# A change to a kernel

A Trainium2 kernel in raw Bass. Each change is traced through the code before it is run; then its result is given, and at the end why.

## The inputs

The reference program's inputs, by name, type and shape:

~~~text
L0_attn_x: float32 [4, 1024, 128]
L0_attn_w_down_q: float32 [64, 128]
L0_attn_w_down_kv: float32 [64, 128]
L0_attn_w_up_q: float32 [1024, 64]
L0_attn_w_up_k: float32 [1024, 64]
L0_attn_w_up_v: float32 [1024, 64]
L0_attn_w_out: float32 [128, 1024]
L0_attn_ln_scale: float32 [128]
L0_attn_ln_bias: float32 [128]
L0_ffn_router_kernel_DE: float32 [128, 8]
L0_ffn_kernel_gating_EDF: float32 [8, 128, 256]
L0_ffn_kernel_up_EDF: float32 [8, 128, 256]
L0_ffn_kernel_down_EFD: float32 [8, 256, 128]
~~~

## The kernel

This version passes the check below. Parts that the changes do not touch are left out, as marked.

~~~python
from contextlib import ExitStack
from itertools import count
import numpy as np
import concourse.bass as bass
from concourse import mybir
F32 = mybir.dt.float32
F32R = mybir.dt.float32r
F16 = mybir.dt.float16
BF16 = mybir.dt.bfloat16
U32 = mybir.dt.uint32
ALU = mybir.AluOpType
ACT = mybir.ActivationFunctionType
AX = mybir.AxisListType.X
P = 128
B, S, D = 4, 1024, 128
H, DH = 16, 64
# ... lines 17 to 21 left out
TILES = S // P
HALF = 512
CHUNKS = S // HALF
PAIRS = H // 2
STEPS = 16
FT = F // P
VW = 130
VLO = VW - DH
WBLOCKS = 5
GROUPS = PAIRS * B
LAST = GROUPS - 1
EXPERT_UNITS = CHUNKS * E
TURNS = EXPERT_UNITS * FT
ROUTE_TURNS = (22, 24, 25, 26, 27, 28, 29, 29)
SPLIT_LAG = 2
DOWN_LAG = 4
HALF_TILES = HALF // P
ROUTE = 17
PROJ = ((1, 0), (1, 1), (0, 0), (0, 1))
SCANS = 2 * TILES
SCORE_BANKS, JOB_BANKS = 3, 3
KEY_TILES = 2 * STEPS
LAG = 3
PROJ_STEPS = (0, 2, 4, 6)
# ... lines 46 to 72 stand in the diff
        if g and s == attn_steps(g)[c]:
            jobs.append((3, ("attn", g - 1, c)))
        if g and s == out_steps(g)[c]:
            jobs.append((3, ("out", g - 1, c)))
    if g % B == 0 and s in (W_TURN_STEP, MIX_STEP):
# ... lines 78 to 87 stand in the diff
FIRST_SIDES = [k for k in range(JOB_BANKS) if k != BANK_OF[("turn", LAST, 1)]]
def low_parts_done(step):
    own = POOL_STEPS if step % STEPS in POOL_STEPS else DVE_STEPS
    return own is POOL_STEPS, len(own) * (step // STEPS) + own.index(step % STEPS) + 1
def program(nc, x, w_pairs, w_out, w_down, ln_scale, ln_bias, router, w_gate, w_up, w_dn,
            rope_cos, rope_sin, identity, expert_rows, expert_ids, out):
    with ExitStack() as ctx:
        def sb(name, shape, dt=F32, where=ctx):
            return where.enter_context(nc.sbuf_tensor(name, shape, dt))
        def sem(name):
            return ctx.enter_context(nc.semaphore(name))
        psum = ctx.enter_context(nc.psum_tensor("psum", [P, 8, HALF], F32))
        score_ps = [psum[:, i] for i in range(SCORE_BANKS)]
        bank = [psum[:, SCORE_BANKS + i] for i in range(JOB_BANKS)]
# ... lines 102 to 109 left out
        first_ps = [bank[k] for k in FIRST_SIDES]
# ... lines 111 to 120 left out
        oacc = sb("oacc", [D, B, S])
# ... lines 122 to 125 left out
        o_now = sb("o_now", [D, S])
# ... lines 127 to 131 left out
        with ExitStack() as phase:
            def sb1(name, shape, dt=F32):
                return sb(name, shape, dt, phase)
            cos_sb = sb1("cos_sb", [P, S])
            sin_sb = sb1("sin_sb", [P, S])
            c_both = [[sb1(f"c_both{i}{b}", [P, S], F16) for b in range(B)] for i in range(2)]
# ... lines 138 to 141 left out
            t_sin = [sb1(f"t_sin{i}", [P, HALF]) for i in range(2)]
            t_swapped = [sb1(f"t_swapped{i}", [P, HALF]) for i in range(2)]
            rot = [sb1(f"rot{i}", [P, S]) for i in range(2)]
            qk_hi = [[sb1(f"qk_hi{p}{i}", [P, S], F16) for i in range(2)] for p in range(2)]
            qk_lo = [[sb1(f"qk_lo{p}{i}", [P, S], F16) for i in range(2)] for p in range(2)]
            q_both, k_twice = [[], []], [[], []]
            for i in range(2):
                for h in range(2):
                    q_both[i].append(sb1(f"q_both{i}{h}", [P, S], F16))
                    k_twice[i].append(sb1(f"k_twice{i}{h}", [P, S], F16))
# ... lines 152 to 156 left out
            q_max = [sb1(f"q_max{h}", [DH + 1, S], F16) for h in range(2)]
            k_ones = [sb1(f"k_ones{h}", [DH + 1, S], F16) for h in range(2)]
            max_all = [sb1(f"max_all{h}", [P, TILES]) for h in range(2)]
            max_turned = [sb1(f"max_turned{h}", [TILES, P], F16) for h in range(2)]
            probs = [sb1(f"probs{i}", [P, 2, HALF]) for i in range(4)]
            probs_lo = [sb1(f"probs_lo{i}", [P, 2, HALF], F16) for i in range(4)]
            o_rden = [sb1(f"o_rden{i}", [P, 4]) for i in range(2)]
            attn = sb1("attn", [P, TILES, P])
            o_part = [sb1(f"o_part{c}", [D, HALF]) for c in range(CHUNKS)]
            aT_hi = sb1("aT_hi", [P, S], F16)
            aT_lo = sb1("aT_lo", [P, S], F16)
            wo_raw = sb1("wo_raw", [P, D])
            wo_hi = sb1("wo_hi", [P, D], F16)
# ... lines 170 to 176 stand in the diff
            n_front = [probs[0][:].rearrange("p a (t d) -> p (a t) d", d=D), attn[:]]
            hT = probs[1][:].rearrange("p a n -> p (a n)")
            c_hi = probs[2][:].rearrange("p a n -> p (a n)").bitcast(F16)[:, 0:S]
            c_lo = probs[3][:].rearrange("p a n -> p (a n)").bitcast(F16)[:, 0:S]
            var_y = sb1("var_y", [P, B * TILES])
            rstd_y = sb1("rstd_y", [P, B * TILES])
            sdev_y = sb1("sdev_y", [P, B * TILES])
            shift_y = sb1("shift_y", [P, B * TILES])
        stage = [raw_two[:, k % 2 * E * F:(k % 2 + 1) * E * F] for k in range(3)]
        router_sb = sb("router_sb", [D, E])
# ... lines 187 to 215 left out
        zT = sb("zT", [D, S])
        zT_hi = sb("zT_hi", [D, S], F32R)
        zT_lo = sb("zT_lo", [D, S], F32R)
# ... lines 219 to 226 left out
        wT = sb("wT", [2 * E, S], F32R)
        act_sb = [sb(f"act_sb{i}", [P, HALF]) for i in range(2)]
        wrow_sb = [sb(f"wrow_sb{i}", [P, HALF]) for i in range(2)]
        actw_sb = [sb(f"actw_sb{i}", [P, HALF]) for i in range(2)]
        fuse = [sb(f"fuse{i}", [P, HALF]) for i in range(4)]
        f_hi = [sb(f"f_hi{i}", [P, HALF], F32R) for i in range(4)]
        f_lo = [sb(f"f_lo{i}", [P, HALF], F32R) for i in range(4)]
        dT = sb("dT", [D, HALF])
        consts_in, tables_in, eps_set, fills_done = sem("consts_in"), sem("tables_in"), sem("eps_set"), sem("fills_done")
        x_in = [sem(f"x_in{b}") for b in range(B)]
        x_first, x_rest = sem("x_first"), sem("x_rest")
        ln_stats, ln_moments, ln_sdev, ln_rstd = sem("ln_stats"), sem("ln_moments"), sem("ln_sdev"), sem("ln_rstd")
        ln_steps, y_sdev, ln_y_inverse = sem("ln_steps"), sem("y_sdev"), sem("ln_y_inverse")
        n_turned, h_done = sem("n_turned"), sem("h_done")
        c_ready, c_hi_done, c_lo_done, c_in = sem("c_ready"), sem("c_hi_done"), sem("c_lo_done"), sem("c_in")
        shift_done, n_ready = sem("shift_done"), [sem(f"n_ready{b}") for b in range(B)]
        rows_ready, cv_hi_done, cv_done = sem("rows_ready"), sem("cv_hi_done"), sem("cv_done")
        raw_in, w_hi_done, w_done = sem("raw_in"), sem("w_hi_done"), sem("w_done")
        wo_in, w_turned_ready, wv_done, mix_ready = sem("wo_in"), sem("w_turned_ready"), sem("wv_done"), sem("mix_ready")
        wo_hi_done, wo_done = sem("wo_hi_done"), sem("wo_done")
        proj_ready, proj_taken = sem("proj_ready"), sem("proj_taken")
        swap_in = [sem("swap_in0"), sem("swap_in1")]
        diff_ready, base_ready, ahead_done, scan_done = (
            sem("diff_ready"), sem("base_ready"), sem("ahead_done"), sem("scan_done"))
        turn_ready, turn_taken, k_diff_done = sem("turn_ready"), sem("turn_taken"), sem("k_diff_done")
        out_ready, attn_taken, aT_hi_done = sem("out_ready"), sem("attn_taken"), sem("aT_hi_done")
# ... lines 253 to 259 stand in the diff
        lo_dve, lo_pool = sem("lo_dve"), sem("lo_pool")
        pv_done, o_recip, o_done = sem("pv_done"), sem("o_recip"), sem("o_done")
        o_moved, o_turned, y_done, res_done, x1_done = (
            sem("o_moved"), sem("o_turned"), sem("y_done"), sem("res_done"), sem("x1_done"))
        econsts_in, rows_loaded, rows_done = sem("econsts_in"), sem("rows_loaded"), sem("rows_done")
        stage_in = [sem(f"stage_in{i}") for i in range(3)]
        stage_hi, stage_lo, down_lo = sem("stage_hi"), sem("stage_lo"), sem("down_lo")
        st_done, mv_done, dev_done, inv_done = (
            [sem(f"{name}{k}") for k in range(3)] for name in ("st_done", "mv_done", "dev_done", "inv_done"))
        n1_done, z_done, nf_done = sem("n1_done"), sem("z_done"), sem("nf_done")
        z_turned, z_copied, z_hi_done, z_lo_done = sem("z_turned"), sem("z_copied"), sem("z_hi_done"), sem("z_lo_done")
        logits_ready, route_dve, route_act = sem("logits_ready"), sem("route_dve"), sem("route_act")
        w_turned, wT_done = sem("w_turned"), sem("wT_done")
        gate_ready, wrow_ready, up_ready, down_done = (
            sem("gate_ready"), sem("wrow_ready"), sem("up_ready"), sem("down_done"))
        act_done, wrow_done, actw_done = sem("act_done"), sem("wrow_done"), sem("actw_done")
        fuse_done, f_hi_done, f_lo_done = sem("fuse_done"), sem("f_hi_done"), sem("f_lo_done")
        dT_done, d_turned, d_taken, result_done, stored = (
            sem("dT_done"), sem("d_turned"), sem("d_taken"), sem("result_done"), sem("stored"))
# ... lines 279 to 281 left out
        FRONT_TILES = [slice(0, TILES), slice(TILES, B * TILES)]
# ... lines 283 to 291 left out
        def _(sp):
            sp.dma_start(batch_of(x_front, 0), in_dram(x, 0)).then_inc(x_in[0], 16)
            for dst, src in first_consts:
                sp.dma_start(dst[:], src).then_inc(consts_in, 16)
            def load_blocks(pair):
                sp.dma_start(w_raw[:], w_pairs[bass.ds(pair, 1)].rearrange("a p c n -> p (a c) n")).then_inc(raw_in, 16)
            def load_output(pair):
                sp.dma_start(wo_raw[:], w_out[bass.ds(pair, 1)].rearrange("a p n -> (a p) n")).then_inc(wo_in, 16)
            load_blocks(0)
            load_output(0)
            for dst, src in tables:
                sp.dma_start(dst[:], src).then_inc(tables_in, 16)
            for b in range(1, B):
                sp.dma_start(batch_of(x_front, b), in_dram(x, b)).then_inc(x_in[b], 16)
            def put_latents(b):
                for part, (src, done) in enumerate(((c_hi, c_hi_done), (c_lo, c_lo_done))):
                    sp.wait_ge(done, b + 1)
                    for i in range(2):
                        sp.dma_start(c_both[i][b][part * DH:(part + 1) * DH, :],
                                     src[i * DH:(i + 1) * DH, :]).then_inc(c_in, 16)
            def swap_rows(n, j):
                sp.wait_ge(proj_taken, 4 * n + (j + 1))
                if n or j >= 2:
                    sp.wait_ge(rope_sum, 4 * n + (j - 1))
                for odd in range(2):
# ... lines 317 to 328 stand in the diff
                sp.wait_ge(qk_lo_done, 2 * n + 2)
                if n >= 2:
                    sp.wait_ge(scores_ready, KEY_TILES * (n - 1))
                put(q_both[par][h][0:DH, :], qk_hi[par][0], h, both_in[h])
                put(k_twice[par][h][0:DH, :], qk_hi[par][1], h, both_in[h])
                put(k_twice[par][h][DH:P, :], qk_hi[par][1], h, both_in[h])
                put(q_both[par][h][DH:P, :], qk_lo[par][0], h, both_in[h])
            def put_score(n, h):
                if n:
                    sp.wait_ge(scores_ready, n * KEY_TILES - (KEY_TILES // 2) * (1 - h))
                put(q_max[h][0:DH, :], qk_hi[n % 2][0], h, score_in[h])
                put(k_ones[h][0:DH, :], qk_lo[n % 2][1], h, score_in[h])
            def put_rows(n, h):
                sp.wait_ge(turn_taken, 2 * n + (h + 1))
                sp.dma_start(q_max[h][DH:DH + 1, :], max_turned[h][:]).then_inc(rows_put[h], 16)
            put_latents(0)
            for j in range(4):
# ... lines 346 to 361 stand in the diff
            for n in range(2):
                sp.dma_start(stage[n], experts[n][0]).then_inc(stage_in[n], 16)
            for g in range(LAST):
                if g:
                    put_score(g, 1)
                if g < LAST - 1:
                    swap_rows(g + 2, 0)
                if g:
                    put_rows(g, 1)
                put_both(g + 1, 0)
                if g < LAST - 1:
                    swap_rows(g + 2, 1)
                put_both(g + 1, 1)
                if g < LAST - 1:
                    swap_rows(g + 2, 2)
# ... lines 377 to 384 stand in the diff
                    sp.wait_ge(mix_ready, g // B + 1)
                    load_output(g // B + 1)
            put_score(LAST, 1)
            put_rows(LAST, 1)
            sp.wait_ge(pv_done, STEPS * LAST)
            sp.dma_start(batch_of(x_all, 0), in_dram(x, 0)).then_inc(x_first, 16)
            for dst, src in expert_consts:
                sp.dma_start(dst[:], src).then_inc(econsts_in, 16)
            sp.wait_ge(stage_lo, 1)
            sp.dma_start(stage[2], experts[2][0]).then_inc(stage_in[2], 16)
            sp.wait_ge(scores_ready, KEY_TILES * LAST + KEY_TILES // 2 + 1)
            for b in range(1, B):
                sp.dma_start(batch_of(x_all, b), in_dram(x, b)).then_inc(x_rest, 16)
            sp.wait_ge(scores_ready, KEY_TILES * PAIRS * B)
            sp.dma_start(rows_in[:], expert_rows).then_inc(rows_loaded, 16)
            for b in range(B):
                sp.wait_ge(result_done, b + 1)
                sp.dma_start(in_dram(out, b), batch_of(x_all, b)).then_inc(stored, 16)
            sp.wait_ge(stored, 16 * B)
        @block.tensor
        def _(pe):
            def free(before):
                if before is None:
                    return
                kind, n, at = before
                if kind == "proj":
                    pe.wait_ge(proj_taken, 4 * n + (at + 1))
                elif kind == "diff":
                    pe.wait_ge(ahead_done, SCANS * n + (at + 1))
                elif kind == "base":
                    pe.wait_ge(scan_done, SCANS * n + (at + 1))
                elif kind == "turn":
                    pe.wait_ge(turn_taken, 2 * n + (at + 1))
                elif kind == "attn":
                    pe.wait_ge(attn_taken, 2 * n + (at + 1))
                elif kind == "out":
                    pe.wait_ge(out_copied, 2 * n + (at + 1))
                elif kind == "wturn":
                    pe.wait_ge(wv_done, n + 1)
                else:
                    pe.wait_ge(wo_done, n + 1)
            def project(n, j, bank):
                a, t = PROJ[j]
                if j == 0 and n % B == 0:
                    pe.wait_ge(w_done, n // B + 1)
                for w in (w_hi, w_lo):
                    mm = pe.matmul(bank, w[:, a, :], c_both[a][n % B][:, t * HALF:(t + 1) * HALF],
# ... lines 432 to 451 stand in the diff
                pe.transpose(bank[:, 0:P], w_raw[:, 4, :], ident[:]).then_inc(w_turned_ready, 1)
            def mix_output(pair, bank):
                pe.wait_ge(wv_done, pair + 1)
                pe.wait_ge(wo_in, 16 * pair + 16)
                pe.matmul(bank[:, 0:D], wv_turned[:], wo_raw[:], start=True, stop=True).then_inc(mix_ready, 1)
            def turn_attention(m, bank, c):
                pe.wait_ge(o_done, m * 4 + (3 + c))
                for t in range(HALF // P):
                    mm = pe.transpose(bank[:, t * P:(t + 1) * P], attn[:, c * (HALF // P) + t, :], ident[:])
                mm.then_inc(out_ready, 1)
            def project_out(m, bank, c):
# ... lines 463 to 465 left out
                for k, (w, a) in enumerate(((wo_hi, aT_hi), (wo_lo, aT_hi), (wo_hi, aT_lo))):
                    mm = pe.matmul(bank, w[:], a[:, c * HALF:(c + 1) * HALF], start=k == 0, stop=k == 2)
                mm.then_inc(out_ready, 1)
            def score(g, s, i, first):
                par, h, qh, kp = g % 2, s // 8, s % 8 // 4, s % 4
                tile = 2 * s + i
                at = tile % SCORE_BANKS
                if tile >= SCORE_BANKS:
                    pe.wait_ge(probs_done, g * KEY_TILES + (tile - SCORE_BANKS + 1))
                elif not first:
                    pe.wait_ge(probs_done, g * KEY_TILES - ((KEY_TILES - 1 - at) % SCORE_BANKS))
# ... lines 477 to 481 left out
                pe.matmul(score_ps[at], k_twice[par][h][:, k0:k0 + P],
                          q_both[par][h][:, qh * HALF:(qh + 1) * HALF], start=True, stop=False)
                mm = pe.matmul(score_ps[at], k_ones[h][:, k0:k0 + P],
                               q_max[h][:, qh * HALF:(qh + 1) * HALF], start=False, stop=True)
                mm.then_inc(scores_ready, 1)
            def values(g, s, i, first):
                t = s % STEPS
# ... lines 489 to 496 left out
                for q in range(4):
# ... lines 498 to 501 left out
                    pe.matmul(acc[:, 0:DH], high[:, q * P:(q + 1) * P, 1], v[:, VLO:VW], start=False, stop=False,
# ... lines 503 to 507 left out
            def run(job):
                kind, n, at = job
                dst = bank[BANK_OF[job]]
                free(BEFORE[job])
                if kind == "proj":
                    project(n, at, dst)
                elif kind in ("diff", "base"):
                    scan(kind, n, at, dst)
                elif kind == "turn":
                    turn_maxima(n, at, dst)
                elif kind == "attn":
                    turn_attention(n, dst, at)
                elif kind == "out":
                    project_out(n, dst, at)
                elif kind == "wturn":
# ... lines 523 to 525 left out
            def attend(g, beside=None):
                for s in range(STEPS):
                    jobs = jobs_in(g, s)
                    for k in range(4):
# ... lines 530 to 533 left out
                        for place, job in jobs:
                            if place == k:
                                run(job)
                    if beside:
                        beside(s)
            def turn_tokens(side, src, at, signal, banks=side_ps):
                for t in range(HALF_TILES):
                    mm = pe.transpose(banks[side][:, t * P:(t + 1) * P], src(at * HALF_TILES + t), ident[:])
# ... lines 542 to 561 left out
            def hidden(dst, w_hi, w_lo, e, ft, c):
                f0 = e * F + ft * P
                for k, (w, z) in enumerate(((w_hi, zT_hi), (w_lo, zT_hi), (w_hi, zT_lo))):
                    mm = pe.matmul(dst, w[:, f0:f0 + P], z[:, c * HALF:(c + 1) * HALF], start=k == 0, stop=k == 2)
# ... lines 566 to 578 left out
            def spread_weights(b, u, first):
# ... lines 580 to 584 left out
                pe.matmul(wrow_ps, rows_r[:, e * P:(e + 1) * P], wT[:, c * HALF:(c + 1) * HALF],
# ... lines 586 to 640 left out
            def first_input(s):
# ... lines 642 to 647 left out
                if s == INPUT_TURN:
                    pe.wait_ge(out_copied, 2 * LAST)
# ... lines 650 to 663 left out
            def latents(b):
# ... lines 665 to 667 left out
                for c in range(CHUNKS):
                    mm = pe.matmul(latent_ps[:, c, :], wd_sb[:], hT[:, c * HALF:(c + 1) * HALF], start=True, stop=True)
# ... lines 670 to 672 left out
                for t in range(TILES):
                    mm = pe.matmul(rows_ps[:, t * DH:(t + 1) * DH], hT[:, t * P:(t + 1) * P], wd_sb[:, DH:P],
                                   start=True, stop=True)
                mm.then_inc(rows_ready, 1)
            pe.wait_ge(consts_in, 16 * len(first_consts))
            turn_batch(0)
            latents(0)
            pe.wait_ge(c_in, 64)
            for job in FRONT_PROJ[0]:
                run(job)
            turn_batch(1)
            latents(1)
            for job in FRONT_SCANS[0]:
# ... lines 686 to 699 stand in the diff
            pe.wait_ge(c_in, 64 * B)
            pe.wait_ge(fills_done, FILLS)
            for g in range(LAST):
                attend(g)
            attend(LAST, first_input)
            for s in range(STEPS, STEPS + LAG):
                for i in range(2):
                    values(LAST, s - LAG, i, False)
            turn_routing(0)
            for c in range(CHUNKS):
                turn_attention(LAST, last_ps[c], c)
            for c in range(CHUNKS):
                project_out(LAST, last_ps[CHUNKS + c], c)
# ... lines 713 to 723 left out
        def _(act):
# ... lines 725 to 727 left out
            def part_heads(pair):
                act.wait_ge(w_turned_ready, pair + 1)
                src = bank[BANK_OF[("wturn", pair, 0)]]
                for h in range(2):
                    rows = slice(h * DH, (h + 1) * DH)
                    last = act.activation(wv_turned[rows, rows], src[rows, rows], ACT.Copy)
                last.then_inc(wv_done, 1)
            def split_output(pair):
                act.wait_ge(mix_ready, pair + 1)
                act.activation(wo_hi[:], bank[BANK_OF[("mix", pair, 0)]][:, 0:D], ACT.Copy).then_inc(wo_hi_done, 1)
# ... lines 738 to 743 left out
            def normalise_batch(b):
                act.wait_ge(shift_done, 1)
                act.wait_ge(n_turned, b - 1)
                for t in range(TILES):
                    at = b * TILES + t
                    last = act.activation(n_front[1 - b % 2][:, t, :], x_front[:, at, :], ACT.Identity, scale=rstd_y[:, at:at + 1],
                                          bias=shift_y[:, at:at + 1])
# ... lines 751 to 755 left out
                act.activation(hT, flat(turn_ps), ACT.Identity, scale=scale_sb[:], bias=bias_sb[:]).then_inc(h_done, 1)
            def split_latents(b):
                act.wait_ge(c_ready, b + 1)
                if b:
                    act.wait_ge(c_in, 64 * b)
                act.activation(c_hi, flat(latent_ps), ACT.Copy).then_inc(c_hi_done, 1)
            def split_rows(b):
                act.wait_ge(rows_ready, b + 1)
                act.activation(cv[b][:, :, 0:DH], rows_ps.rearrange("p (t d) -> p t d", d=DH), ACT.Copy).then_inc(cv_hi_done, 1)
            def split_rotated(n, j):
                a, t = PROJ[j]
# ... lines 767 to 774 stand in the diff
            def look_ahead(n, m):
                act.wait_ge(diff_ready, SCANS * n + (m + 1))
                if n or m >= 2:
                    act.wait_ge(scan_done, SCANS * n + (m - 1))
                act.activation(ahead[m % 2], bank[BANK_OF[("diff", n, m)]], ACT.Relu).then_inc(ahead_done, 1)
            def split_attention(m, c, src=None):
                act.wait_ge(out_ready, 4 * m + (c + 1))
                act.activation(aT_hi[:, c * HALF:(c + 1) * HALF], bank[BANK_OF[("attn", m, c)]] if src is None else src, ACT.Copy).then_inc(aT_hi_done, 1)
            def copy_projected(m, c, src=None):
                act.wait_ge(out_ready, 4 * m + (c + 3))
                act.activation(o_part[c][:], bank[BANK_OF[("out", m, c)]] if src is None else src, ACT.Copy).then_inc(out_copied, 1)
# ... lines 786 to 793 left out
            def copy_input(n, c):
                act.wait_ge(z_turned, CHUNKS * n + (c + 1))
                act.activation(zT[:, c * HALF:(c + 1) * HALF], sides(n)[c], ACT.Copy).then_inc(z_copied, 1)
            def split_input(n, c):
                cols = slice(c * HALF, (c + 1) * HALF)
# ... lines 799 to 806 left out
            def copy_routing(n, c):
                act.wait_ge(w_turned, CHUNKS * n + (c + 1))
                act.activation(wT[:, c * HALF:(c + 1) * HALF], sides(n)[1 - c][0:2 * E, :], ACT.Copy).then_inc(wT_done, 1)
# ... lines 810 to 883 left out
                if s == INPUT_NORM:
                    deviations(1, 0)
                if s == INPUT_TURN + 1:
                    for c in range(CHUNKS):
                        copy_input(0, c)
                    split_input(0, 0)
                if s == INPUT_TURN + 3:
                    router_exp(0)
                if s == INPUT_TURN + 4:
                    chosen_exp(0)
# ... lines 894 to 901 stand in the diff
                            split_attention(g - 1, c)
                        if g and s == out_steps(g)[c]:
                            copy_projected(g - 1, c)
                    if g < LAST - 1 and s in HIGH_STEPS:
                        split_rotated(g + 2, HIGH_STEPS.index(s))
                    if g % B == 0 and s == W_TURN_STEP:
                        part_heads(g // B)
                    if g % B == 0 and s == MIX_STEP:
                        split_output(g // B)
                    if g % B == 1 and g // B < PAIRS - 1 and s == WEIGHTS_STEP:
# ... lines 912 to 930 left out
            for m in range(4):
                look_ahead(0, m)
            scale_batch(2)
            normalise_batch(3)
            split_latents(2)
            split_rows(2)
            for m in range(4, TILES):
                look_ahead(0, m)
            scale_batch(3)
            for j in range(4):
                split_rotated(1, j)
            split_latents(3)
# ... lines 943 to 948 stand in the diff
            attend(LAST, first_input)
            split_expert_weights(2)
            for c in range(CHUNKS):
                copy_routing(0, c)
            for c in range(CHUNKS):
                split_attention(LAST, c, last_ps[c])
            for c in range(CHUNKS):
                copy_projected(LAST, c, last_ps[CHUNKS + c])
            expert_turns(0, True, True)
            for i in range(B - 2):
                expert_turns(i + 1, False, True)
# ... lines 960 to 967 left out
        def _(dve):
# ... lines 969 to 972 left out
            def split_output(pair):
                dve.wait_ge(wo_hi_done, pair + 1)
                dve.tensor_tensor(wo_lo[:], bank[BANK_OF[("mix", pair, 0)]][:, 0:D], wo_hi[:], ALU.subtract).then_inc(wo_done, 1)
            spares = count()
            def standing():
                at = next(spares) % 16
                dve.memset(spare[:, at:at + 1], 0.0)
# ... lines 980 to 1010 left out
            def split_rows(b):
                dve.wait_ge(cv_hi_done, b + 1)
                dve.tensor_tensor(cv[b][:, :, VLO:VW], rows_ps.rearrange("p (t d) -> p t d", d=DH), cv[b][:, :, 0:DH],
                                  ALU.subtract).then_inc(cv_done, 1)
            def rotate(n, j):
                a, t = PROJ[j]
                cols = slice(t * HALF, (t + 1) * HALF)
                src = bank[BANK_OF[("proj", n, j)]]
                dve.wait_ge(proj_ready, 4 * n + (j + 1))
                if n and t == 0:
                    dve.wait_ge(qk_lo_done, 2 * n - a)
                dve.tensor_tensor(rot[a][:, cols], src, cos_sb[:, cols], ALU.mult)
                if n or j >= 2:
                    dve.wait_ge(swap_in[j % 2], 32 * (2 * n + j // 2))
                dve.tensor_tensor(t_sin[j % 2][:], src, sin_sb[:, cols], ALU.mult).then_inc(proj_taken, 1)
            def key_difference(n):
# ... lines 1027 to 1033 stand in the diff
                    dve.wait_ge(scan_done, SCANS * n + (m - 1))
                dve.tensor_tensor_reduce(scan_out[m % 2], bank[BANK_OF[("base", n, m)]], ahead[m % 2], 1.0, LOWEST,
                                         ALU.add, ALU.max, max_all[a][:, t:t + 1]).then_inc(scan_done, 1)
            def take_maxima(n, a):
                dve.wait_ge(turn_ready, 2 * n + (a + 1))
                if n:
                    dve.wait_ge(rows_put[a], 16 * n)
                dve.tensor_scalar(max_turned[a][:], bank[BANK_OF[("turn", n, a)]][0:TILES, 0:P], -1.0, None,
                                  ALU.mult).then_inc(turn_taken, 1)
            def split_attention(m, c, src=None):
                cols = slice(c * HALF, (c + 1) * HALF)
                dve.wait_ge(aT_hi_done, CHUNKS * m + (c + 1))
                dve.tensor_tensor(aT_lo[:, cols], bank[BANK_OF[("attn", m, c)]] if src is None else src, aT_hi[:, cols], ALU.subtract).then_inc(attn_taken, 1)
# ... lines 1047 to 1052 left out
            def lagged(g, s, finishes):
                if (s >= 1 or finishes) and s <= STEPS and (s - 1) % STEPS in DVE_STEPS:
# ... lines 1055 to 1057 left out
            def normalise_values(g, half):
                h, qh = half % 4 // 2, half % 2
                acc = outacc[:, half % 2, 0:4 * VLO].rearrange("p (q n) -> p q n", n=VLO)
                dve.wait_ge(pv_done, g * STEPS + 4 * half + 4)
                dve.reciprocal(o_rden[half % 2][:], acc[:, :, DH]).then_inc(o_recip, 1)
                dve.wait_ge(o_recip, g * 4 + (half + 1))
                dve.tensor_tensor(attn[:, qh * 4:(qh + 1) * 4, h * DH:(h + 1) * DH], acc[:, :, 0:DH],
                                  o_rden[half % 2][:].unsqueeze(2).to_broadcast([P, 4, DH]),
# ... lines 1066 to 1071 left out
            def add_residual(n, c):
                tiles = slice(c * HALF_TILES, (c + 1) * HALF_TILES)
# ... lines 1074 to 1112 left out
            def low_input(n, c):
                cols = slice(c * HALF, (c + 1) * HALF)
# ... lines 1115 to 1118 left out
            def route(n, part):
# ... lines 1120 to 1122 left out
                if part == 0:
# ... lines 1124 to 1127 left out
                elif part == 1:
# ... lines 1129 to 1131 left out
                elif part == 2:
# ... lines 1133 to 1137 left out
                elif part == 3:
# ... lines 1139 to 1143 left out
                elif part == 4:
# ... lines 1145 to 1147 left out
                elif part == 5:
# ... lines 1149 to 1151 left out
                elif part == 6:
# ... lines 1153 to 1167 left out
            def expert_turns(b, first, front):
                n = b + 1
                for v in range(TURNS):
# ... lines 1171 to 1177 left out
                    if front:
# ... lines 1179 to 1207 left out
                        for part in range(len(ROUTE_TURNS)):
                            if v == ROUTE_TURNS[part]:
                                route(n, part)
# ... lines 1211 to 1234 left out
            def first_input(s):
                if s == 0:
                    dve.wait_ge(out_added, 2 * (LAST - 2))
# ... lines 1238 to 1262 left out
                if s == INPUT_NORM + 1:
                    inverses(1, 0)
                    for half in range(CHUNKS):
                        normalise_input(0, half)
                if s == INPUT_TURN + 2:
                    low_input(0, 0)
                if s == INPUT_TURN + 3:
                    route(0, 0)
                if s == INPUT_TURN + 4:
                    for part in range(1, 4):
                        route(0, part)
# ... lines 1274 to 1285 stand in the diff
                    if g < LAST - 1 and s in PROJ_STEPS:
                        rotate(g + 2, PROJ_STEPS.index(s))
                    if g < LAST - 1 and s == DIFF_STEP:
                        key_difference(g + 2)
                    if g % B == 0 and s == MIX_STEP:
                        split_output(g // B)
                    if g % B == 1 and g // B < PAIRS - 1 and s == WEIGHTS_STEP:
                        split_weights(g // B + 1)
                    if beside:
                        beside(s)
# ... lines 1296 to 1310 left out
            dve.wait_ge(tables_in, 16 * len(tables))
            for j in range(4):
                rotate(0, j)
                if j == 1:
                    key_difference(0)
            split_latents(1)
            split_rows(1)
            for m in range(4):
                scan(0, m)
            split_latents(2)
# ... lines 1321 to 1327 stand in the diff
                    key_difference(1)
            split_latents(3)
# ... lines 1330 to 1336 stand in the diff
            for s in (STEPS, STEPS + 3):
                if s > STEPS:
                    for part in range(4, len(ROUTE_TURNS)):
                        route(0, part)
                    dve.wait_ge(rows_loaded, 16)
                    dve.tensor_copy(rows_r[:], rows_in[:]).then_inc(rows_done, 1)
                lagged(LAST, s, True)
            for c in range(CHUNKS):
                split_attention(LAST, c, last_ps[c])
            dve.wait_ge(x_rest, 16 * (B - 1))
# ... lines 1347 to 1360 left out
        def _(pool):
            def rope_add(n, j):
                a, t = PROJ[j]
                pool.wait_ge(swap_in[j % 2], 32 * (2 * n + j // 2 + 1))
                part = rot[a][:, t * HALF:(t + 1) * HALF]
                pool.tensor_tensor(part, part, t_swapped[j % 2][:], ALU.subtract).then_inc(rope_sum, 1)
            def low_rotated(n, a):
                par = n % 2
                pool.wait_ge(qk_hi_done, 4 * n + (4 - 2 * a))
                pool.tensor_tensor(qk_lo[par][a][:], rot[a][:], qk_hi[par][a][:], ALU.subtract).then_inc(qk_lo_done, 1)
# ... lines 1371 to 1376 left out
            def add_projected(m, b, c):
                total = oacc[:, b, c * HALF:(c + 1) * HALF]
                pool.wait_ge(out_copied, 2 * m + (c + 1))
                pool.tensor_tensor(total, total, o_part[c][:], ALU.add).then_inc(out_added, 1)
            def attend(g):
                for s in range(STEPS):
                    if s - 1 in POOL_STEPS:
                        low(g, s - 1)
                    elif s == 0 and g:
                        low(g - 1, STEPS - 1)
                    for c in range(CHUNKS):
                        if g and s == ADD_STEPS[c]:
                            add_projected(g - 1, (g - 1) % B, c)
                    if g < LAST - 1:
                        if s in ROPE_STEPS:
                            rope_add(g + 2, ROPE_STEPS.index(s))
# ... lines 1393 to 1400 stand in the diff
            assert len(fills) == FILLS
            for k, (where, value) in enumerate(fills):
                if k:
                    pool.wait_ge(fills_done, k)
                pool.memset(where, value).then_inc(fills_done, 1)
            for j in range(4):
                rope_add(0, j)
            low_rotated(0, 1)
            low_rotated(0, 0)
            for j in range(4):
# ... lines 1411 to 1415 left out
            low(LAST, STEPS - 1)
# ... lines 1417 to 1419 left out
            for c in range(CHUNKS):
                add_projected(LAST, B - 1, c)
# ... lines 1422 to 1442 left out
def rope_tables():
    inv_freq = 1.0 / ROPE_BASE ** (np.arange(0, DH, 2, dtype=np.float32) / DH)
    angles = np.outer(np.arange(S, dtype=np.float32), inv_freq)
# ... lines 1446 to 1448 left out
    sin = np.stack([-sin, sin], axis=-1).reshape(S, DH)
    return (np.ascontiguousarray(np.tile(cos, (1, 2)).T.astype(np.float32)),
            np.ascontiguousarray(np.tile(sin, (1, 2)).T.astype(np.float32)))
def kernel(**inputs):
# ... lines 1453 to 1458 left out
    def swapped(w):
        return w.reshape(H * DH // 2, 2, DH)[:, ::-1].reshape(H * DH, DH)
# ... lines 1461 to 1482 left out
    for name, value in arrays.items():
        fed[f"{name}_dram"] = np.ascontiguousarray(value)
        args[name] = nc.dram_tensor(f"{name}_dram", value.shape, _mybir.dt.from_np(value.dtype), kind="ExternalInput").ap()
    out = nc.dram_tensor("out_dram", (B, S, D), _mybir.dt.float32, kind="ExternalOutput").ap()
# ... lines 1487 to 1489 left out
~~~

## The check

Each version is built for the chip and then run in the instruction-level simulator with its race detector on. The run must end, and the outputs must be finite and agree with the reference within bounds. A version can fail by a data race, a semaphore race, a deadlock, NaN or inf, wrong values, a read of memory that it has not written, or a refusal by the build. The simulator fills memory that was never written with NaN and refuses most reads of bytes that still belong to an earlier tile.

## Change 1, to the kernel above

~~~diff
--- before.py
+++ after.py
@@ -46,27 +46,30 @@
 ROPE_STEPS = (3, 5, 7, 9)
 HIGH_STEPS = (4, 6, 8, 10)
 DIFF_STEP = 8
+SCAN_AHEAD = 4
 LOW_ROTATED_STEPS = (11, 13)
 ATTN_STEPS, OUT_STEPS, ADD_STEPS = (1, 5), (7, 9), (10, 14)
 LAST_ATTN_STEPS, LAST_OUT_STEPS = (6, 6), (8, 8)
-TURN_STEPS = (9, 1)
+TURN_STEP = 13
 W_TURN_STEP, MIX_STEP, WEIGHTS_STEP = 10, 12, 9
 DVE_STEPS = (2, 4, 6, 8, 10, 12)
 POOL_STEPS = tuple(s for s in range(STEPS) if s not in DVE_STEPS)
 OUTPUT_NORM, INPUT_NORM, INPUT_TURN = 5, 9, 11
-FILLS = 16
+FILLS = 12
 def attn_steps(g):
     return LAST_ATTN_STEPS if g == LAST else ATTN_STEPS
 def out_steps(g):
     return LAST_OUT_STEPS if g == LAST else OUT_STEPS
+def scans_in(g, s):
+    at = s // 2 * 2 + SCAN_AHEAD
+    n, m = g + 1 + at // STEPS, at % STEPS
+    return [(n, m)] if n <= LAST else []
 def jobs_in(g, s):
     jobs = []
-    if g < LAST:
-        jobs += [(0, ("diff", g + 1, s)), (2, ("base", g + 1, s))]
-        if s == TURN_STEPS[0]:
-            jobs.append((1, ("turn", g + 1, 0)))
-    if g and s == TURN_STEPS[1]:
-        jobs.append((1, ("turn", g, 1)))
+    for n, m in scans_in(g, s):
+        jobs += [(0 if s % 2 == 0 else 2, ("diff" if s % 2 == 0 else "base", n, m + a)) for a in range(2)]
+    if g < LAST and s == TURN_STEP:
+        jobs += [(1, ("turn", g + 1, a)) for a in range(2)]
     if g < LAST - 1 and s in PROJ_STEPS:
         jobs.append((3, ("proj", g + 2, PROJ_STEPS.index(s))))
     for c in range(CHUNKS):
@@ -78,10 +81,11 @@
         jobs.append((3, ("wturn" if s == W_TURN_STEP else "mix", g // B, 0)))
     return sorted(jobs, key=lambda job: job[0])
 FRONT_PROJ = [[("proj", n, j) for j in range(4)] for n in range(2)]
-FRONT_SCANS = [[(kind, 0, m) for m in range(4 * part, 4 * part + 4) for kind in ("diff", "base")] for part in range(4)]
+FRONT_SCANS = [[(kind, n, m + a) for m in range(first, first + 4, 2) for kind in ("diff", "base") for a in range(2)]
+               for n, first in ((0, 0), (0, 4), (0, 8), (0, 12), (1, 0))]
 FRONT_TURNS = [("turn", 0, a) for a in range(2)]
-IN_ORDER = (FRONT_PROJ[0] + FRONT_SCANS[0] + FRONT_SCANS[1] + FRONT_TURNS[:1] + FRONT_PROJ[1]
-            + FRONT_SCANS[2] + FRONT_SCANS[3] + FRONT_TURNS[1:]
+IN_ORDER = (FRONT_PROJ[0] + FRONT_SCANS[0] + FRONT_SCANS[1] + FRONT_PROJ[1]
+            + FRONT_SCANS[2] + FRONT_SCANS[3] + FRONT_TURNS + FRONT_SCANS[4]
             + [job for g in range(GROUPS) for s in range(STEPS) for _, job in jobs_in(g, s)])
 BANK_OF = {job: k % JOB_BANKS for k, job in enumerate(IN_ORDER)}
 BEFORE = {job: IN_ORDER[k - JOB_BANKS] if k >= JOB_BANKS else None for k, job in enumerate(IN_ORDER)}
@@ -170,7 +174,6 @@
             wo_lo = sb1("wo_lo", [P, D], F16)
             scan_space = x_all[:].rearrange("p t d -> p (t d)")
             scan_half = scan_space.bitcast(F16)
-            q_lone = [[scan_half[:, (2 * p + h) * S:(2 * p + h + 1) * S] for h in range(2)] for p in range(2)]
             k_diff = [scan_half[:, 4 * S + p * HALF:4 * S + (p + 1) * HALF] for p in range(2)]
             scan_out = [scan_half[:, 5 * S + i * HALF:5 * S + (i + 1) * HALF] for i in range(2)]
             ahead = [scan_space[:, 3 * S + i * HALF:3 * S + (i + 1) * HALF] for i in range(2)]
@@ -253,7 +256,6 @@
         out_copied, out_added = sem("out_copied"), sem("out_added")
         rope_sum, qk_hi_done, qk_lo_done = sem("rope_sum"), sem("qk_hi_done"), sem("qk_lo_done")
         both_in = [sem("both_in0"), sem("both_in1")]
-        lone_in = [sem("lone_in0"), sem("lone_in1")]
         score_in = [sem("score_in0"), sem("score_in1")]
         rows_put = [sem("rows_put0"), sem("rows_put1")]
         scores_ready, probs_done = sem("scores_ready"), sem("probs_done")
@@ -317,12 +319,6 @@
                     sp.dma_start(t_swapped[j % 2][odd:P:2, :], t_sin[j % 2][1 - odd:P:2, :]).then_inc(swap_in[j % 2], 16)
             def put(dst, src, h, signal):
                 sp.dma_start(dst, src[h * DH:(h + 1) * DH, :]).then_inc(signal, 16)
-            def put_lone(n):
-                sp.wait_ge(qk_hi_done, 4 * n + 4)
-                if n >= 2:
-                    sp.wait_ge(base_ready, SCANS * (n - 1))
-                for h in range(2):
-                    put(q_lone[n % 2][h][h * DH:(h + 1) * DH, :], qk_hi[n % 2][0], h, lone_in[h])
             def put_both(n, h):
                 par = n % 2
                 sp.wait_ge(qk_hi_done, 4 * n + 4)
@@ -346,16 +342,14 @@
                 swap_rows(0, j)
             put_latents(1)
             sp.wait_ge(fills_done, FILLS)
-            put_lone(0)
             for h in range(2):
                 put_both(0, h)
                 put_score(0, h)
             put_latents(2)
-            put_rows(0, 0)
             for j in range(4):
                 swap_rows(1, j)
             put_latents(3)
-            put_lone(1)
+            put_rows(0, 0)
             put_rows(0, 1)
             for b in range(B):
                 sp.wait_ge(n_ready[b], 1)
@@ -377,8 +371,6 @@
                     swap_rows(g + 2, 3)
                 put_score(g + 1, 0)
                 put_rows(g + 1, 0)
-                if g < LAST - 1:
-                    put_lone(g + 2)
                 if g % B == 0 and g // B < PAIRS - 1:
                     sp.wait_ge(w_turned_ready, g // B + 1)
                     load_blocks(g // B + 1)
@@ -432,20 +424,18 @@
                                    start=w is w_hi, stop=w is w_lo)
                 mm.then_inc(proj_ready, 1)
             def scan(kind, n, m, bank):
-                a, t = m // TILES, m % TILES
+                t, a = m // 2, m % 2
+                rows = slice(a * DH, (a + 1) * DH)
                 if kind == "diff":
-                    if t == 0:
-                        pe.wait_ge(lone_in[a], 16 * n + 16)
                     if m == 0:
+                        pe.wait_ge(qk_hi_done, 4 * n + 4)
                         pe.wait_ge(k_diff_done, n + 1)
-                    keys, done = k_diff[n % 2], diff_ready
+                    keys, done = k_diff[n % 2][rows, :], diff_ready
                 else:
-                    if m == 0:
-                        pe.wait_ge(qk_hi_done, 4 * n + 2)
-                    keys, done = qk_hi[n % 2][1][:, HALF:S], base_ready
-                pe.matmul(bank, q_lone[n % 2][a][:, t * P:(t + 1) * P], keys, start=True, stop=True).then_inc(done, 1)
+                    keys, done = qk_hi[n % 2][1][rows, HALF:S], base_ready
+                pe.matmul(bank, qk_hi[n % 2][0][rows, t * P:(t + 1) * P], keys, start=True, stop=True).then_inc(done, 1)
             def turn_maxima(n, a, bank):
-                pe.wait_ge(scan_done, SCANS * n + TILES * (a + 1))
+                pe.wait_ge(scan_done, SCANS * n + SCANS - 1 + a)
                 pe.transpose(bank[0:TILES, 0:P], max_all[a][:], ident[:]).then_inc(turn_ready, 1)
             def turn_values_weight(pair, bank):
                 pe.wait_ge(raw_in, 16 * pair + 16)
@@ -686,14 +676,14 @@
                 run(job)
             turn_batch(2)
             latents(2)
-            for job in FRONT_SCANS[1] + FRONT_TURNS[:1]:
+            for job in FRONT_SCANS[1]:
                 run(job)
             pe.wait_ge(c_in, 128)
             for job in FRONT_PROJ[1]:
                 run(job)
             turn_batch(3)
             latents(3)
-            for job in FRONT_SCANS[2] + FRONT_SCANS[3] + FRONT_TURNS[1:]:
+            for job in FRONT_SCANS[2] + FRONT_SCANS[3] + FRONT_TURNS + FRONT_SCANS[4]:
                 run(job)
             pe.wait_ge(cv_done, B)
             pe.wait_ge(c_lo_done, B)
@@ -767,8 +757,8 @@
                 cols = slice(t * HALF, (t + 1) * HALF)
                 act.wait_ge(rope_sum, 4 * n + (j + 1))
                 if n >= 2 and t == 0:
+                    act.wait_ge(base_ready, SCANS * (n - 1))
                     for h in range(2):
-                        act.wait_ge(lone_in[h], 16 * (n - 1))
                         act.wait_ge(both_in[h], 64 * (n - 1))
                         act.wait_ge(score_in[h], 32 * (n - 1))
                 act.activation(qk_hi[n % 2][a][:, cols], rot[a][:, cols], ACT.Copy).then_inc(qk_hi_done, 1)
@@ -894,8 +884,8 @@
             def attend(g, beside=None):
                 for s in range(STEPS):
                     exponent(g, s, 0)
-                    if g < LAST:
-                        look_ahead(g + 1, s)
+                    for n, m in scans_in(g, s):
+                        look_ahead(n, m + s % 2)
                     exponent(g, s, 1)
                     for c in range(CHUNKS):
                         if g and s == attn_steps(g)[c]:
@@ -943,6 +933,8 @@
             split_rows(3)
             for m in range(TILES, SCANS):
                 look_ahead(0, m)
+            for m in range(SCAN_AHEAD):
+                look_ahead(1, m)
             act.wait_ge(c_in, 64 * B)
             for g in range(LAST):
                 attend(g)
@@ -1027,7 +1019,7 @@
                 dve.wait_ge(rope_sum, 4 * n + 2)
                 dve.tensor_tensor(k_diff[n % 2], rot[1][:, 0:HALF], rot[1][:, HALF:S], ALU.subtract).then_inc(k_diff_done, 1)
             def scan(n, m):
-                a, t = m // TILES, m % TILES
+                t, a = m // 2, m % 2
                 dve.wait_ge(base_ready, SCANS * n + (m + 1))
                 dve.wait_ge(ahead_done, SCANS * n + (m + 1))
                 if n or m >= 2:
@@ -1274,12 +1266,13 @@
             def attend(g, beside=None):
                 for s in range(STEPS):
                     lagged(g, s, g > 0)
-                    if g and s == TURN_STEPS[1]:
-                        take_maxima(g, 1)
-                    if g < LAST:
-                        scan(g + 1, s)
-                        if s == TURN_STEPS[0]:
-                            take_maxima(g + 1, 0)
+                    if g < LAST and s == TURN_STEP:
+                        for a in range(2):
+                            take_maxima(g + 1, a)
+                    for n, m in scans_in(g, s):
+                        if s % 2:
+                            for a in range(2):
+                                scan(n, m + a)
                     for c in range(CHUNKS):
                         if g and s == attn_steps(g)[c]:
                             split_attention(g - 1, c)
@@ -1321,7 +1314,6 @@
             split_rows(2)
             for m in range(4, TILES):
                 scan(0, m)
-            take_maxima(0, 0)
             for j in range(4):
                 rotate(1, j)
                 if j == 1:
@@ -1330,7 +1322,10 @@
             split_rows(3)
             for m in range(TILES, SCANS):
                 scan(0, m)
-            take_maxima(0, 1)
+            for a in range(2):
+                take_maxima(0, a)
+            for m in range(SCAN_AHEAD):
+                scan(1, m)
             for g in range(LAST):
                 attend(g)
             attend(LAST, first_input)
@@ -1393,8 +1388,7 @@
                         for a in (1, 0):
                             if s == LOW_ROTATED_STEPS[1 - a]:
                                 low_rotated(g + 2, a)
-            fills = [(q_lone[p][h][(1 - h) * DH:(2 - h) * DH, :], 0.0) for p in range(2) for h in range(2)]
-            fills += [(k_ones[h][DH:DH + 1, :], 1.0) for h in range(2)]
+            fills = [(k_ones[h][DH:DH + 1, :], 1.0) for h in range(2)]
             fills += [(wv_turned[:], 0.0)]
             fills += [(cv[b][:, :, DH + k:DH + k + 1], 1.0 - k) for b in range(B) for k in range(2)]
             fills += [(oacc[:].rearrange("p b n -> p (b n)"), 0.0)]
~~~

### Trace

1. The diff, hunk by hunk.
 - Constants: `SCAN_AHEAD = 4`, `TURN_STEP = 13`, `FILLS = 12`. `scans_in` and `jobs_in` issue diff pairs on even steps (place 0), base pairs on odd steps (place 2), and both turns at step 13 (place 1).
 - `FRONT_SCANS`, `IN_ORDER`: pairs; the first four scans of group 1 join the front; `BANK_OF` and `BEFORE` change.
 - `q_lone`, `lone_in`, `put_lone` removed, with their four fills.
 - SP: `put_rows(0, 0)` moves after `put_latents(3)`.
 - PE `scan`: 64-row operands from `qk_hi` and `k_diff`, `t, a = m // 2, m % 2`; `turn_maxima` waits for `SCANS - 1 + a`.
 - ACT `split_rotated`: `lone_in` replaced by `base_ready`; `look_ahead` follows `scans_in`.
 - DVE: `scan` index, `take_maxima` positions, front loops.
 - Pool: shorter `fills`.

2. Coverage. In group g, s=0 gives at=4, (g+1, 4); s=10 gives (g+1, 14); s=12 gives at=16, (g+2, 0); s=14 gives (g+2, 2). The front runs group 0 whole and m=0..3 of group 1. At g=LAST-1, s≥12 names LAST+1 and yields nothing. Every (n, m) appears once. ACT runs `m + s % 2`, DVE both on odd steps, PE both of a kind per step. Counts stay at 16 per group, so the formulas `SCANS * n + (m + 1)` hold.

3. Fills: 2 `k_ones`, 1 `wv_turned`, 8 `cv`, 1 `oacc` = 12, matching `assert len(fills) == FILLS`.

4. Are the matmul operands right? `q_lone` zeroed the other head's rows, so its 128-row product equals the 64-row product over `rows`. Both operands start at partition 0 or 64 alike, which the Trainium skill allows as a row-tile position. It also warns that different row tiles must not write one PSUM bank together. Consecutive jobs have banks k % 3, so diff m and diff m+1 differ, and bank reuse waits through `free` for the reader of the earlier job. Closed.

5. Who orders the first read of `qk_hi`? At m == 0 the diff waits `qk_hi_done` 4n+4 and `k_diff_done` n+1; base follows on the same PE queue. For n=g+2, `split_rotated` runs at steps 4, 6, 8, 10 of g and `key_difference` at step 8; the diff is issued at step 12. For n=1 both are in the front before `FRONT_SCANS[4]`.

6. Who holds off the overwrite of `qk_hi[n % 2]`? `split_rotated(g+2, 0)` has t=0 and waits `base_ready` 16*(g+1): all 16 bases of group g, whose last is issued at step 11 of g-1. For g=0 that is 16, from the front. The Trainium skill says matmuls complete in program order, so the diffs are over too. `both_in` and `score_in` waits stay. `k_diff[g % 2]` is rewritten at DVE step 8 of g, after `scan(g, 15)` on DVE waited for the last base. Closed.

7. `max_all`: does an early scan overwrite a maximum not yet turned? Scan (g+2, 0) is at DVE step 13, but both `take_maxima(g + 1, a)` stand before it and wait `turn_ready` 2n+1 and 2n+2. In the front, `take_maxima(0, 0)` and `(0, 1)` precede `scan(1, 0)`. The turn of a=0 waits scan_done 16n+15, covering even m up to 14; a=1 waits 16n+16. The indices `t, a` agree on PE and DVE. No fault here.

8. Front banks and deadlock. Order in a block: d0 d1 b0 b1 d2 d3 b2 b3. b1 follows d0 (ahead_done 1), d2 follows d1, d3 follows b0 (scan_done 1). `look_ahead(0, 2)` waits scan_done 1, met by scan 0, which needs b0 and `look_ahead(0, 0)`. After b15 come t0 (before it d15), t1 (b14), d(1,0) (b15), d(1,1) (t0), b(1,0) (t1). DVE takes both turns before its scans of group 1. SP's `put_rows(0, 0)` now waits behind `put_latents(3)`, whose producers do not need it; left in its old place it would have held `swap_rows(1, j)`.

9. Middle group, g%4 ≠ 0. Step 0: d4 (before it d3), d5 (b2), proj0 (b3). Step 1: b4 (d4), b5 (d5), attn0 (proj0). Step 2: d6 (b4), d7 (b5), proj1 (attn0). b5 needs `look_ahead` 5, which ACT runs in step 1 after `exponent(g, 1, 0)`. Step 9: b12 (out0), b13 (d12), out1 (d13). Step 12: d'0 (d15), d'1 (b14). Step 13: t0 (b15), t1 (d'0), b'0 (d'1), b'1 (t0). Step 14: d'2 (t1), d'3 (b'0). Each named release is issued on ACT or DVE at or before the step concerned.

10. Is a cycle possible where g%4 = 0? wturn at step 10 and mix at step 12 shift the banks: t1 follows d'1, thus `look_ahead(g+2, 1)` at ACT step 13, behind `exponent(g, 13, 0)`. PE reaches t1 at place 1. This is safe if the step's first score is issued by place 1; lines 530 to 533, which issue scores and values, are left out, so it stays unproved. `look_ahead(n, 1)` itself needs scan_done 16n, met at step 11. b'0 follows mix, released by DVE at step 12.

11. Buffers `ahead` and `scan_out` alternate by m % 2; `look_ahead` and `scan` wait scan_done 16n+m-1, hence scan m-2 is over. `max_turned` waits rows_put 16n, from `put_rows(g, a)`, queued before step 13. SP's `put_rows(g + 1, 0)` now waits until step 13, with the scores of g+1 still to come; the weight loads behind it serve later groups.

12. The end. `turn(LAST, 1)` is at step 13 of LAST-1, followed only by two attn and two out jobs, as before: fifth from the end of an order of unchanged length. Its bank, and so `FIRST_SIDES`, is unchanged. The `x_rest` load into `x_all` waits for scores of h=1, which need row 1, the turn and all 16 scans. Batch 0 covers only bytes `q_lone` used.

13. Forecast: the riskiest new access is PE's direct read of `qk_hi` beside ACT's rewrite, closed by `act.wait_ge(base_ready, SCANS * (n - 1))`; the early write of `max_all` is closed by the order in DVE's step 13. The one residue is the unseen score position in step 10. A pass is expected.

Verdict before the run: it passes the check (chance of passing: 87 in 100).

### Result

The version passed the check. It also gave the right result on a Trainium2 chip.

## Why change 1 passed

A near version deadlocked:

~~~text
DeadlockException: Deadlock detected!
simulate(): machine quiescent with 53 timeline(s) still parked — deadlock:
  core 0 I-177: parked on SemWait { wait: SyncWait { sync_type: semaphore, id: 149, ant_name: Some("turn_taken"), wait_mode: sem_ge_imm, wait_value: Some(3), wait_reg: None }, receive_overhead_ns: 0 }
  core 0 I-2059: parked on SemWait { wait: SyncWait { sync_type: semaphore, id: 149, ant_name: Some("turn_taken"), wait_mode: sem_ge_imm, wait_value: Some(3), wait_reg: None }, receive_overhead_ns: 29 }
~~~

From that version to this one:

~~~diff
--- before.py
+++ after.py
@@ -361,4 +361,6 @@
                 if g < LAST - 1:
                     swap_rows(g + 2, 0)
+                if g:
+                    put_rows(g, 1)
                 put_both(g + 1, 0)
                 if g < LAST - 1:
@@ -370,5 +372,4 @@
                 put_score(g + 1, 0)
                 put_rows(g + 1, 0)
-                put_rows(g + 1, 1)
                 if g % B == 0 and g // B < PAIRS - 1:
                     sp.wait_ge(w_turned_ready, g // B + 1)
@@ -377,4 +378,5 @@
                     load_output(g // B + 1)
             put_score(LAST, 1)
+            put_rows(LAST, 1)
             sp.wait_ge(pv_done, STEPS * LAST)
             sp.dma_start(batch_of(x_all, 0), in_dram(x, 0)).then_inc(x_first, 16)
@@ -1265,11 +1267,11 @@
                 for s in range(STEPS):
                     lagged(g, s, g > 0)
+                    if g < LAST and s == TURN_STEP:
+                        for a in range(2):
+                            take_maxima(g + 1, a)
                     for n, m in scans_in(g, s):
                         if s % 2:
                             for a in range(2):
                                 scan(n, m + a)
-                    if g < LAST and s == TURN_STEP:
-                        for a in range(2):
-                            take_maxima(g + 1, a)
                     for c in range(CHUNKS):
                         if g and s == attn_steps(g)[c]:
~~~

The easiest place to break was DVE's step 13 in `attend`. There PE issues d'0, d'1 at step 12, then t0, t1 at place 1 and b'0, b'1 at place 2 (at g = 0, `mix` stands between d'1 and t0). With three job banks, b'1 reuses the bank of t0 in both orders, so `free` makes PE wait `turn_taken` 2n+1. Only DVE's `take_maxima` raises that count. DVE's `scan(g + 2, 1)` in turn waits `base_ready` for b'1.

The passing version puts `take_maxima(g + 1, a)` before the scan loop, so the release comes first. The near version put it after. At g = 0, DVE would stand in `scan(2, 1)` waiting `base_ready` 34, while b'1 waits for turn (1, 0). The message shows two waits for `turn_taken` 3 = 2*1+1. Likely they are PE's `free` and SP's `put_rows(1, 0)`; the message names no engine and no DVE wait.

The rule comes from the code: an in-order queue must not wait for work that needs its own later instruction.

SP's `put_rows(g, 1)` also stands behind `put_score(g, 1)`, which waits `scores_ready` `n * KEY_TILES`. The near version's early `put_rows(g + 1, 1)` had no such wait, so row `DH` could be overwritten while scores read it (not run).

The trace in hindsight. The cause was reached only in part. Step 9 found the deciding edge, "b'1 (t0)", but closed it with "at or before the step concerned" and did not check DVE's order inside step 13. Step 7 quoted the right order, but for `max_all`. That order does protect it; b'0 also follows both turns on PE, and `scan` waits for its `base_ready`, so the bytes were covered twice. Step 13 therefore named the lesser risk. Step 8 did apply the deadlock order, to the front only.



Step 10 rested on left-out score lines; the pass settles that no cycle arises there. The chip run gave the right result as well.

To carry over. When jobs are regrouped over rotating PSUM banks, follow each reuse wait to the instruction that releases it, and check inside the step that the releasing engine does not first wait for the job held back.
